# A change to a kernel

A Trainium2 kernel in raw Bass. Each change is traced through the code before it is run; then its result is given, and at the end why.

## The inputs

From the reference program:

~~~python
kernel_name = 'mk_adaln_ffn_d2_seqx_r4_91ae7b'
~~~

The reference program's inputs, by name, type and shape:

~~~text
x: float32 [32, 64, 1024]
cond_128: float32 [32, 128]
fside_S_0: float32 [64]
L0_cond_weight: float32 [64, 16, 9]
L0_cond_c_weight: float32 [64, 128]
L0_ffn_W: float32 [1024, 1024]
L0_ffn_b: float32 [1024]
L0_ffn_A: float32 [64, 1024]
L0_ffn_B: float32 [1024, 64]
L0_ffn_gate_w: float32 [4, 1024]
L0_ffn_gate_b: float32 [4]
L1_cond_W0: float32 [128, 128]
L1_cond_b0: float32 [128]
L1_cond_W1: float32 [128, 128]
L1_cond_b1: float32 [128]
L1_cond_W2: float32 [128, 8]
L1_cond_b2: float32 [8]
L1_cond_weight: float32 [8, 64, 64, 1]
L1_cond_bias_k: float32 [8, 64]
L1_ffn_W_base: float32 [1024, 1024]
L1_ffn_b_base: float32 [1024]
L1_ffn_W_router: float32 [8, 1024]
L1_ffn_b_router: float32 [8]
L1_ffn_lora_A: float32 [8, 1024, 16]
L1_ffn_lora_B: float32 [8, 16, 1024]
~~~

## The kernel

This version passes the check below. Parts that the changes do not touch are left out, as marked.

~~~python
from contextlib import ExitStack
import numpy as np
import concourse.bass as bass
from concourse import mybir
F32 = mybir.dt.float32
F32R = mybir.dt.float32r
ALU = mybir.AluOpType
ACT = mybir.ActivationFunctionType
AX_X = mybir.AxisListType.X
P = 128
NB, CH, D = 32, 64, 1024
TILES = NB * CH // P
PAIRS = TILES // 2
NCH = D // P
HK = NCH // 2
BANK = 512
GROUPS, TAPS, PAD = 4, 9, 4
GC = CH // GROUPS
POS = P // GC
QB = D // POS
QX = QB + 1
TOEP = 2 * POS + POS - 1
RANK = 64
RANKS = (8, 16, 32, 64)
HID0 = RANK + len(RANKS)
BIAS_HI, BIAS_LO = 64, 96
ROWS0 = BIAS_LO + 1
# ... lines 28 to 33 stand in the diff
HMAX, PMAX = max(HALF), max(PLAIN)
A11, A12, A21, A22 = range(4)
S1, S2, S3, S4 = range(4)
B11, T3, B21, B22, T1, T2, T4 = range(7)
B12 = T3
SLOTS = 7
P1, P2, P3, P4, P5, P6, P7 = range(7)
SUMS_AT = (T1, T3, T4, T2)
T_AT = {i: SUMS_AT.index(i) for i in SUMS_AT}
# ... lines 43 to 59 left out
AGG_PAIR, PREP_FIRST, PREP_LAST = 2, 3, 6
def layer(g):
    return g // PAIRS
def build(nc, x, xblk, toep, wcat0, bcat0, bias0, wcat1, bcat1, b_base, pack, rows, mixw, bias_k, out):
# ... lines 64 to 71 left out
    ts_d = scratch("ts_scratch", (4, P, HK, HMAX))
    with ExitStack() as ctx:
# ... lines 74 to 79 left out
        with (nc.sbuf_tensor("wb_raw", [P, SLOTS, HK, HMAX], F32) as wb_raw,
              nc.sbuf_tensor("wp_raw", [P, NCH, PMAX], F32) as wp_raw,
              nc.sbuf_tensor("lb_raw", [P, D], F32) as lb_raw):
            pass
        wb_lo = sb("wb_lo", [P, SLOTS, HK, HMAX], F32R)
        wp_lo = sb("wp_lo", [P, NCH, PMAX], F32R)
        lb_lo = sb("lb_lo", [P, D], F32R)
        wb_hi = sb("wb_hi", [P, SLOTS, HK, HMAX], F32R)
# ... lines 88 to 95 left out
        bbase = filt[:, :, :].rearrange("p g c -> p (g c)")
# ... lines 97 to 102 left out
        bias_raw = mixw_sb[:, :, :].rearrange("p m c -> p (m c)")
# ... lines 104 to 125 left out
        with nc.sbuf_tensor("w_raw", [P, NCH, W0COLS], F32) as w_raw:
# ... lines 127 to 130 left out
        b_x, b_y, b_z, b_w = bank("b_x"), bank("b_y"), bank("b_z"), bank("b_w")
        b_p = [bank("b_p0"), bank("b_p1")]
        b_m, b_u = bank("b_m"), bank("b_u")
        s_pk, s_rw, s_bk, s_mixw = sem("s_pk"), sem("s_rw"), sem("s_bk"), sem("s_mixw")
        s_filt = [sem(f"s_filt{g}") for g in range(GROUPS)]
        s_lb, s_bias0, s_bbase = sem("s_lb"), sem("s_bias0"), sem("s_bbase")
# ... lines 137 to 141 left out
        slot_loaded = [sem(f"slot_loaded{i}") for i in range(SLOTS)]
        wp_loaded, lb_loaded = sem("wp_loaded"), sem("lb_loaded")
        ctx_stored, aggb_stored, agg_stored = sem("ctx_stored"), sem("aggb_stored"), sem("agg_stored")
        prep_raw, prep_stored = sem("prep_raw"), sem("prep_stored")
        whi_done, wlo_done = sem("whi_done"), sem("wlo_done")
        t_sum = sem("t_sum")
        thi_done = [sem(f"thi_done{i}") for i in range(SLOTS)]
        tlo_done = [sem(f"tlo_done{i}") for i in range(SLOTS)]
        lbhi_done, lblo_done, bias_split = sem("lbhi_done"), sem("lblo_done"), sem("bias_split")
        ahi_done = [sem(f"ahi_done{i}") for i in range(4)]
        alo_done = [sem(f"alo_done{i}") for i in range(4)]
        s_sum = sem("s_sum")
        shi_done = [sem(f"shi_done{i}") for i in range(4)]
        slo_done = [sem(f"slo_done{i}") for i in range(4)]
# ... lines 156 to 161 left out
        mix_done, sum_done = sem("mix_done"), sem("sum_done")
        dense0_done = sem("dense0_done")
        pl_done = sem("pl_done")
        p_done = [sem(f"p{i + 1}_done") for i in range(7)]
        c11_done, c12_done, c21_done, c22_done = sem("c11_done"), sem("c12_done"), sem("c21_done"), sem("c22_done")
        q_done = [sem("q0_done"), sem("q1_done")]
        took_p1, took_p5, took_u2, took_w = sem("took_p1"), sem("took_p5"), sem("took_u2"), sem("took_w")
        fin11, fin12, fin21, fin22 = sem("fin11"), sem("fin12"), sem("fin21"), sem("fin22")
        finq = [sem("finq0"), sem("finq1")]
        x_biased = [sem(f"x_biased{q}") for q in range(4)]
        gate_op, gate_max, exp_done = sem("gate_op"), sem("gate_max"), sem("exp_done")
        gated, ut_done = sem("gated"), sem("ut_done")
        consts = sem("consts")
# ... lines 175 to 181 left out
        LAST = 2 * PAIRS - 1
        GATE0, GATE1 = 7, 6
        N_CONSTS = 9 + EXP
        CONVS = 2 * TILES
        def hi(part):
            return part.bitcast(F32)
        def region(q, l):
            return q // 2, *((0, HALF[l]) if q % 2 == 0 else (HALF[l], D))
        def slot_b(part, i, l):
            return part[:, i, :, 0:HALF[l]]
        def raw_block(kc, i):
            h = HALF[0]
            return w_raw[:, kc + HK * (i // 2), h * (i % 2):h * (i % 2) + h]
        def prep_block(i):
            return praw[:, HMAX * i:HMAX * i + HMAX]
        def slot_part(part, i, n):
            return part[:, i, HK // 2 * n:HK // 2 * (n + 1), 0:HALF[1]]
        def plain_part(part, n):
# ... lines 200 to 217 stand in the diff
            def load_blocks(T):
                if T < TILES:
                    sp.dma_start(blk[T % 2][:, :], xblk[T]).then_inc(blk_loaded[T % 2], 16)
                elif T < 2 * TILES:
                    sp.dma_start(blk[T % 2][:, 0:D], x1_t[T - TILES]).then_inc(blk_loaded[T % 2], 16)
            def load_rows(g):
                if g <= LAST:
                    l = layer(g)
                    src = (ctx_d, aggb_d)[l].rearrange("(g n) c -> g (n c)", n=4)[g - PAIRS * l]
# ... lines 227 to 246 left out
            for g in range(GROUPS):
                src = bass.AP(toep.tensor, g * GC * TOEP * GC, [[TOEP * GC, GC], [GC, POS], [1, 2 * P]])
# ... lines 249 to 290 left out
            sp.wait_ge(fin22, 1)
            sp.wait_ge(finq[1], 1)
            store_x(3, 0)
            stored(2, 0)
            load_x(2, 1)
# ... lines 296 to 310 stand in the diff
                    sp.wait_ge(fin22, g)
                    sp.wait_ge(finq[1], g)
                    store_x(3, g - 1)
                    sp.wait_ge(fin12, g)
                    store_x(1, g - 1)
                    stored(3, g - 1)
                    stored(1, g - 1)
# ... lines 318 to 327 stand in the diff
                if g == AGG_PAIR + 1:
# ... lines 329 to 355 stand in the diff
                    if g == PAIRS - 2:
                        sp.wait_ge(agg_stored, 16)
                    load_agg(g + 2)
# ... lines 359 to 365 stand in the diff
                if g < LAST and not turns:
                    load_x(2, g + 1)
            sp.wait_ge(fin22, LAST + 1)
            sp.wait_ge(finq[1], LAST + 1)
            store_x(3, LAST)
            sp.wait_ge(fin12, LAST + 1)
# ... lines 372 to 376 left out
        def _(pool):
# ... lines 378 to 389 left out
            pool.memset(keep[:, 0:1], 1.0).then_inc(consts, 1)
            pool.wait_ge(consts, N_CONSTS - 3)
            pool.memset(hi(ut_lo[RANK:P, :, :]), 0.0).then_inc(consts, 1)
            pool.wait_ge(consts, N_CONSTS - 2)
            pool.memset(hi(ut_lo[BIAS_HI:BIAS_HI + 1, :, :]), 1.0).then_inc(consts, 1)
            pool.wait_ge(consts, N_CONSTS - 1)
# ... lines 396 to 401 stand in the diff
                pool.wait_ge(t_sum, 4 * kc + 2)
# ... lines 403 to 425 stand in the diff
                pool.wait_ge(alo_done[A11], g + 1)
                pool.wait_ge(s_sum, n + 1)
                pool.tensor_tensor(mixed[:, A21, :, :], mixed[:, A11, :, :], mixed[:, A21, :, :], ALU.subtract).then_inc(s_sum, 1)
                pool.wait_ge(s_sum, n + 2)
                pool.tensor_tensor(mixed[:, A11, :, :], mixed[:, A22, :, :], mixed[:, A11, :, :], ALU.subtract).then_inc(s_sum, 1)
                pool.wait_ge(alo_done[A12], g + 1)
                pool.wait_ge(s_sum, n + 3)
                pool.tensor_tensor(mixed[:, A12, :, :], mixed[:, A12, :, :], mixed[:, A11, :, :], ALU.subtract).then_inc(s_sum, 1)
# ... lines 434 to 440 stand in the diff
                pool.tensor_tensor(prep_block(3), prep_block(3), prep_block(0), ALU.subtract).then_inc(prep_sum, 1)
                pool.wait_ge(prep_sum, n + 3)
                pool.tensor_tensor(prep_block(2), prep_block(2), prep_block(3), ALU.subtract).then_inc(prep_sum, 1)
            def split_slot(i):
                pool.wait_ge(slot_hi[i], 2)
                pool.tensor_tensor(slot_part(wb_lo, i, 1), slot_part(wb_raw, i, 1), hi(slot_part(wb_hi, i, 1)),
                                   ALU.subtract).then_inc(slot_lo[i], 1)
            def split_plain():
                pool.wait_ge(plain_hi, 2)
                pool.tensor_tensor(plain_part(wp_lo, 1), plain_part(wp_raw, 1), hi(plain_part(wp_hi, 1)),
                                   ALU.subtract).then_inc(plain_lo, 1)
            def split_rank():
                pool.wait_ge(rank_hi, 2)
                pool.tensor_tensor(rank_part(lb_lo, 1), rank_part(lb_raw, 1), hi(rank_part(lb_hi, 1)),
                                   ALU.subtract).then_inc(rank_lo, 1)
            def add_base(q, g):
                if PAIRS <= g <= LAST:
# ... lines 458 to 465 stand in the diff
                    pool.memset(praw[:, :], 0.0).then_inc(agg_zero, 1)
                if PREP_FIRST <= g <= PREP_LAST:
# ... lines 468 to 485 stand in the diff
                    add_base(1, g)
                if g + 1 != PAIRS:
                    add_base(0, g + 1)
                if g < LAST:
                    sums(g + 1)
        @block.scalar
        def _(act):
# ... lines 493 to 500 left out
            def split_t(i, kc):
                act.wait_ge(t_sum, 4 * kc + T_MADE[i])
                act.copy(wb_hi[:, i, kc, 0:HALF[0]], raw_block(kc, T_AT[i])).then_inc(thi_done[i], 1)
# ... lines 504 to 507 left out
            def split_a(op, g):
                T = 2 * g + op // 2
                if layer(g) == 0:
                    act.wait_ge(sum_done, 2 * T + 2)
                else:
                    act.wait_ge(sum_done, 2 * T + 1 + op % 2)
                a_free(act, op, g)
                act.copy(a_hi[:, op, :, :], mixed[:, op, :, :]).then_inc(ahi_done[op], 1)
# ... lines 516 to 524 stand in the diff
                act.copy(s_hi[:, i, :, :], mixed[:, S_AT[i], :, :]).then_inc(shi_done[i], 1)
            def split_ut(T):
                s, g = T % 2, T // 2
                act.wait_ge(ut_done, T + 1)
                if g > 0:
                    act.wait_ge((c12_done, c22_done)[s], g)
                act.copy(ut_hi[:, s, :], b_u[:, P * s:P * s + P]).then_inc(uthi_done, 1)
                if T < TILES:
                    act.copy(ut_lo[0:RANK, s, :], b_u[0:RANK, P * s:P * s + P]).then_inc(uthi_second, 1)
            def gate_exp(T):
                if T < TILES:
                    act.wait_ge(gate_max, T + 1)
                    act.activation(ex[:, :], sc[:, 0:4], ACT.Exp, bias=st[:, 0:1],
                                   accum_out=st[:, 1:2]).then_inc(exp_done, 1)
            def prep_load(g):
# ... lines 540 to 543 left out
                kc = g - PREP_FIRST
# ... lines 545 to 547 left out
            def prep_store(g):
                kc = g - PREP_FIRST
# ... lines 550 to 552 left out
            def place_kernels(half):
                act.wait_ge(agg_zero, 1)
                act.wait_ge(agg_mm, half + 1)
                src = b_m[:, :].rearrange("p (o t) -> p t o", t=TILES)
                dst = praw[:, :].rearrange("p (t n o) -> p t n o", t=TILES, n=2)
# ... lines 558 to 563 stand in the diff
                    act.copy(slot_part(wb_hi, i, n), slot_part(wb_raw, i, n)).then_inc(slot_hi[i], 1)
            def split_plain():
                act.wait_ge(wp_loaded, 16)
                for n in range(2):
                    act.copy(plain_part(wp_hi, n), plain_part(wp_raw, n)).then_inc(plain_hi, 1)
            def split_rank():
                act.wait_ge(lb_loaded, 16)
                for n in range(2):
                    act.copy(rank_part(lb_hi, n), rank_part(lb_raw, n)).then_inc(rank_hi, 1)
# ... lines 573 to 583 left out
            for k in range(2, NCH):
                split_w(k)
            split_a(A21, 0)
            split_a(A22, 0)
            act.wait_ge(s_lb, 16)
# ... lines 589 to 651 stand in the diff
                if g == AGG_PAIR:
                    place_kernels(1)
        @block.vector
        def _(dve):
# ... lines 656 to 664 left out
            def split_t(i, kc):
                dve.wait_ge(thi_done[i], kc + 1)
                dve.tensor_tensor(wb_lo[:, i, kc, 0:HALF[0]], raw_block(kc, T_AT[i]), hi(wb_hi[:, i, kc, 0:HALF[0]]),
                                  ALU.subtract).then_inc(tlo_done[i], 1)
            def split_slot(i):
                dve.wait_ge(slot_hi[i], 1)
                dve.tensor_tensor(slot_part(wb_lo, i, 0), slot_part(wb_raw, i, 0), hi(slot_part(wb_hi, i, 0)),
                                  ALU.subtract).then_inc(slot_lo[i], 1)
            def split_plain():
                dve.wait_ge(plain_hi, 1)
                dve.tensor_tensor(plain_part(wp_lo, 0), plain_part(wp_raw, 0), hi(plain_part(wp_hi, 0)),
                                  ALU.subtract).then_inc(plain_lo, 1)
            def split_rank():
                dve.wait_ge(rank_hi, 1)
                dve.tensor_tensor(rank_part(lb_lo, 0), rank_part(lb_raw, 0), hi(rank_part(lb_hi, 0)),
                                  ALU.subtract).then_inc(rank_lo, 1)
# ... lines 681 to 699 stand in the diff
                src = mix_bank(T, n)
                if T < TILES:
                    row = ctx_row[:, s:s + 1, CH * n:CH * n + CH].to_broadcast([P, POS, CH])
                    dst = mixed[:, 2 * s:2 * s + 2, :, CH * n:CH * n + CH].rearrange("p q a c -> p (q a) c")
                    dve.tensor_tensor(dst, src[:, :].rearrange("p (a c) -> p a c", c=CH), row, ALU.add).then_inc(sum_done, 1)
                else:
                    row = ctx_row[:, s:s + 1, :].to_broadcast([P, HK, P])
                    dve.tensor_tensor(mixed[:, 2 * s + n, :, :], src[:, :].rearrange("p (a c) -> p a c", c=P), row,
                                      ALU.add).then_inc(sum_done, 1)
            def split_a(op, g):
                dve.wait_ge(ahi_done[op], g + 1)
                dve.tensor_tensor(a_lo[:, op, :, :], mixed[:, op, :, :], hi(a_hi[:, op, :, :]),
# ... lines 712 to 718 stand in the diff
                s = T % 2
                src = b_u[:, P * s:P * s + P]
                dve.wait_ge(uthi_done, T + 1)
                if T < TILES:
                    dve.tensor_tensor(ut_hi[RANK:P, s, :], src[RANK:P, :], hi(ut_hi[RANK:P, s, :]),
                                      ALU.subtract).then_inc(utlo_done, 1)
                else:
                    dve.tensor_tensor(ut_lo[:, s, :], src, hi(ut_hi[:, s, :]), ALU.subtract).then_inc(utlo_done, 1)
            def gate0(T):
# ... lines 728 to 778 left out
            def take(src, q, g, done):
                l = layer(g)
                s, a, _ = region(q, l)
                b = a + HALF[l]
                if l == 0:
                    dve.wait_ge(x_loaded[q], 16 * (g + 1))
                else:
                    dve.wait_ge(x_biased[q], g - PAIRS + 1)
                dve.tensor_tensor(xs[s][:, a:b], src[:, 0:HALF[l]], xs[s][:, a:b], ALU.add).then_inc(done, 1)
            def take_plain(s, g):
                l = layer(g)
                q = 2 * s + 1
                if l == 0:
                    dve.wait_ge(x_loaded[q], 16 * (g + 1))
                else:
                    dve.wait_ge(x_biased[q], g - PAIRS + 1)
                dve.wait_ge(q_done[s], g + 1)
                dve.tensor_tensor(xs[s][:, 2 * HALF[l]:D], b_p[s][:, 0:REST[l]], xs[s][:, 2 * HALF[l]:D],
                                  ALU.add).then_inc(finq[s], 1)
# ... lines 798 to 840 left out
            split_a(A21, 0)
            split_a(A22, 0)
            dve.wait_ge(aggb_mm, 1)
            dve.tensor_copy(aggb_sb[:, :], b_u[0:NB, 3 * P:3 * P + CH]).then_inc(aggb_copied, 1)
            dve.wait_ge(consts, N_CONSTS)
# ... lines 846 to 863 stand in the diff
            sum_mix(3, 0)
            split_ut(1)
# ... lines 866 to 900 stand in the diff
                if g == PAIRS - 1:
                    split_plain()
# ... lines 903 to 919 stand in the diff
                if g < LAST:
                    sum_mix(2 * g + 3, 1)
                dve.wait_ge(c21_done, g + 1)
                take(b_w, 2, g, took_w)
                take_plain(1, g)
# ... lines 925 to 942 stand in the diff
        @block.tensor
        def _(pe):
            def conv_half(T, n, dst_bank, between=None):
                s = T % 2
                pe.wait_ge(blk_loaded[s], 16 * (T // 2) + 16)
                for g in range(GROUPS):
                    at = (n * GROUPS + g) * QX
# ... lines 950 to 989 left out
            def product(g, n, dst_bank, x_hi, x_lo, i, first=True):
# ... lines 991 to 995 left out
                for k in range(HK):
                    pe.matmul(dst, x_hi[:, k, :], w_hi[:, k, :], start=(first and k == 0), stop=False,
                              skip_group_check=not first)
                    pe.matmul(dst, x_hi[:, k, :], w_lo[:, k, :], start=False, stop=False, skip_group_check=not first)
                    ins = pe.matmul(dst, x_lo[:, k, :], w_hi[:, k, :], start=False, stop=(k == HK - 1),
                                    skip_group_check=not first)
                ins.then_inc(p_done[n], 1)
# ... lines 1003 to 1009 stand in the diff
                pe.wait_ge(gated, 4 * T + 4)
                if T > 0:
                    pe.wait_ge(utlo_done, T)
                    pe.wait_ge(uthi_second, min(T, TILES))
                pe.transpose(b_u[:, P * s:P * s + P], u_sb[:, s, :], ident[:, :]).then_inc(ut_done, 1)
            def lora(T, dst_bank, a, b, done):
# ... lines 1016 to 1028 left out
            def mlp(m, rhs):
                w = pk[:, PK_W0 + EMB * m:PK_W0 + EMB * (m + 1)]
                pe.matmul(b_u[:, NB * m:NB * m + NB], w, rhs, start=True, stop=True).then_inc(mlp_mm, 1)
# ... lines 1032 to 1039 stand in the diff
                         (banks[1][:, 0:h], wb_hi[:, i, kc, 0:h], wb_lo[:, i, kc, 0:h]),
# ... lines 1041 to 1061 stand in the diff
            mlp(0, pk[:, PK_C:PK_C + NB])
            for n in range(5):
                c = pk[:, PK_C:PK_C + NB] if n == 0 else pk[:, PK_C + n - 1:PK_C + n].to_broadcast([P, P])
                ins = pe.matmul(b_z[0:NB if n == 0 else P, CH * n:CH * n + CH], c, pk[:, PK_CW:PK_CW + CH],
# ... lines 1066 to 1074 left out
            conv_half(0, 1, b_w)
            pe.wait_ge(consts, 3)
            pe.wait_ge(att_op, 5)
            pe.transpose(b_u[:, 2 * P:2 * P + NB], att_rep[:, :, :].rearrange("b o k -> b (o k)"),
# ... lines 1079 to 1122 stand in the diff
                for m in range(MIXES // 2):
# ... lines 1124 to 1137 stand in the diff
                if g == AGG_PAIR + 1:
                    pe.wait_ge(agg_read, 4)
                if g < LAST:
                    pe.wait_ge(sum_done, 2 * (t2 + 1))
# ... lines 1142 to 1162 stand in the diff
                product_s(g, P5, b_y, S1, T1)
                if g == PAIRS:
                    pe.wait_ge(rank_lo, 2)
                lora(t1, b_z, 0, h, c11_done)
                lora(t1, b_p[0], 2 * h, D, q_done[0])
                if g == AGG_PAIR:
# ... lines 1169 to 1191 stand in the diff
                lora(t1, b_y, h, 2 * h, c12_done)
_OUT = (NB, CH, D)
def _layout(inp):
# ... lines 1195 to 1203 left out
    wcat1 = np.concatenate([a["L1_ffn_W_base"], lora_a, a["L1_ffn_W_router"]]).T
    wcat1 = wcat1.reshape(NCH, P, W1COLS).transpose(1, 0, 2)
# ... lines 1206 to 1230 left out
~~~

## The check

Each version is built for the chip and then run in the instruction-level simulator with its race detector on. The run must end, and the outputs must be finite and agree with the reference within bounds. A version can fail by a data race, a semaphore race, a deadlock, NaN or inf, wrong values, a read of memory that it has not written, or a refusal by the build. The simulator fills memory that was never written with NaN and refuses most reads of bytes that still belong to an earlier tile.

## Change 1, to the kernel above

~~~diff
--- before.py
+++ after.py
@@ -28,6 +28,7 @@
 EXP, ER = 8, 16
 HID1 = EXP * ER + EXP
 W0COLS, W1COLS = D + HID0, D + HID1
+FULL = 2
 HALF = (432, 464)
 PLAIN = (W0COLS - 2 * HALF[0], W1COLS - 2 * HALF[1])
 REST = (D - 2 * HALF[0], D - 2 * HALF[1])
@@ -200,18 +201,20 @@
             return part[:, HK * n:HK * (n + 1), 0:PLAIN[1]]
         def rank_part(part, n):
             return part[:, D // 2 * n:D // 2 * (n + 1)]
+        def made(g):
+            return g - FULL + 1
         def a_free(eng, op, g):
-            if g == 1:
-                eng.wait_ge(dense0_done, 1 + op // 2)
-            elif g > 1:
+            if 1 <= g <= FULL:
+                eng.wait_ge(dense0_done, 2 * g - 1 + op // 2)
+            elif g > FULL:
                 if op == A11:
-                    eng.wait_ge(p_done[P1], g - 1)
+                    eng.wait_ge(p_done[P1], made(g - 1))
                 if op == A12:
-                    eng.wait_ge(p_done[P2], g - 1)
+                    eng.wait_ge(p_done[P2], made(g - 1))
                 if op == A21:
                     eng.wait_ge(pl_done, 2 * g)
                 if op == A22:
-                    eng.wait_ge(p_done[P4], g - 1)
+                    eng.wait_ge(p_done[P4], made(g - 1))
         S_ORDER = (S1, S3, S2, S4)
         @block.sync
         def _(sp):
@@ -296,15 +299,6 @@
             stored(3, 0)
             load_x(3, 1)
             sp.wait_ge(aggb_stored, 16)
-            def load_slot(i, product):
-                sp.wait_ge(p_done[product], PAIRS - 1)
-                if i in SUMS_AT:
-                    src = ts_d[SUMS_AT.index(i)]
-                else:
-                    first = HK * (i in (B21, B22))
-                    at = HALF[1] * (i == B22)
-                    src = wcat1[:, first:first + HK, at:at + HALF[1]]
-                sp.dma_start(slot_b(wb_raw, i, 1), src).then_inc(slot_loaded[i], 16)
             for g in range(1, LAST + 1):
                 turns = g == PAIRS - 1
                 if g > 1:
@@ -318,10 +312,6 @@
                     if g == PAIRS:
                         for q in (0, 3, 1, 2):
                             load_x(q, g)
-                        sp.wait_ge(c12_done, g)
-                        sp.wait_ge(c22_done, g)
-                        sp.dma_start(lb_raw[:, :], bcat1).then_inc(lb_loaded, 16)
-                        load_slot(B22, P3)
                     else:
                         load_x(3, g)
                         load_x(1, g)
@@ -329,27 +319,14 @@
                     sp.wait_ge(agg_read, 4)
                     sp.dma_start(agg_d.rearrange("t p c -> p t c"),
                                  praw[:, :].rearrange("p (t c) -> p t c", c=P)).then_inc(agg_stored, 16)
-                if turns:
-                    sp.wait_ge(mix_done, 2 * TILES)
-                    sp.dma_start(bbase, b_base.partition_broadcast(P)).then_inc(s_bbase, 16)
-                    sp.wait_ge(pl_done, 2 * PAIRS)
-                    sp.dma_start(wp_raw[:, :, 0:PLAIN[1]], wcat1[:, :, 2 * HALF[1]:]).then_inc(wp_loaded, 16)
-                    sp.wait_ge(prep_stored, 16 * (PREP_LAST - PREP_FIRST + 1))
-                    load_slot(B11, P1)
-                    load_slot(B21, P2)
                 if g < LAST:
                     sp.wait_ge(mix_done, 2 * (2 * g + 2) + 2)
                     load_blocks(2 * g + 4)
-                if turns:
-                    load_slot(T4, P4)
-                    load_slot(T1, P5)
                 sp.wait_ge(fin11, g + 1)
                 store_x(0, g)
                 stored(0, g)
                 if g < LAST and not turns:
                     load_x(0, g + 1)
-                if turns:
-                    load_slot(T2, P6)
                 if g < LAST:
                     sp.wait_ge(mix_done, 2 * (2 * g + 3) + 2)
                     load_blocks(2 * g + 5)
@@ -359,7 +336,7 @@
                     sp.wait_ge(sum_done, 2 * (2 * g + 3) + 2)
                     load_rows(g + 2)
                 if turns:
-                    load_slot(T3, P7)
+                    sp.dma_start(bbase, b_base.partition_broadcast(P)).then_inc(s_bbase, 16)
                 sp.wait_ge(fin21, g + 1)
                 store_x(2, g)
                 stored(2, g)
@@ -396,6 +373,7 @@
             pool.memset(hi(ut_lo[BIAS_LO:BIAS_LO + 1, :, :]), 1.0).then_inc(consts, 1)
             pool.wait_ge(consts, N_CONSTS)
             pool.wait_ge(wlo_done, 2 * NCH)
+            pool.wait_ge(alo_done[A22], 2)
             for kc in range(HK):
                 pool.tensor_tensor(raw_block(kc, 0), raw_block(kc, 1), raw_block(kc, 0), ALU.subtract).then_inc(t_sum, 1)
                 pool.tensor_tensor(raw_block(kc, 1), raw_block(kc, 3), raw_block(kc, 1), ALU.subtract).then_inc(t_sum, 1)
@@ -403,23 +381,8 @@
                 pool.tensor_tensor(raw_block(kc, 3), raw_block(kc, 3), raw_block(kc, 0), ALU.subtract).then_inc(t_sum, 1)
                 pool.wait_ge(t_sum, 4 * kc + 3)
                 pool.tensor_tensor(raw_block(kc, 2), raw_block(kc, 2), raw_block(kc, 3), ALU.subtract).then_inc(t_sum, 1)
-                if kc == 0:
-                    pool.wait_ge(t_sum, 4)
-                    pool.wait_ge(lbhi_done, 2)
-                    pool.tensor_tensor(lb_lo[BIAS_LO:ROWS0, :], bias_raw[BIAS_LO:ROWS0, :], hi(lb_lo[BIAS_LO:ROWS0, :]),
-                                       ALU.subtract).then_inc(bias_split, 1)
-                    pool.wait_ge(bias_split, 1)
-            def split_t(i, kc):
-                pool.wait_ge(thi_done[i], kc + 1)
-                pool.tensor_tensor(wb_lo[:, i, kc, 0:HALF[0]], raw_block(kc, T_AT[i]), hi(wb_hi[:, i, kc, 0:HALF[0]]),
-                                   ALU.subtract).then_inc(tlo_done[i], 1)
-            for kc in range(HK // 2, HK):
-                for i in (T1, T2, T4):
-                    split_t(i, kc)
-            for kc in range(HK // 2, HK):
-                split_t(T3, kc)
             def sums(g):
-                n = 4 * (g - 1)
+                n = 4 * (g - FULL)
                 pool.wait_ge(alo_done[A21], g + 1)
                 pool.wait_ge(alo_done[A22], g + 1)
                 pool.tensor_tensor(mixed[:, A22, :, :], mixed[:, A21, :, :], mixed[:, A22, :, :], ALU.add).then_inc(s_sum, 1)
@@ -434,7 +397,7 @@
             def prep(g):
                 n = 4 * (g - PREP_FIRST)
                 pool.wait_ge(prep_raw, 32 * (g - PREP_FIRST + 1))
-                pool.wait_ge(p_done[P5], g)
+                pool.wait_ge(p_done[P5], made(g))
                 pool.tensor_tensor(prep_block(0), prep_block(1), prep_block(0), ALU.subtract).then_inc(prep_sum, 1)
                 pool.tensor_tensor(prep_block(1), prep_block(3), prep_block(1), ALU.subtract).then_inc(prep_sum, 1)
                 pool.wait_ge(prep_sum, n + 2)
@@ -458,8 +421,8 @@
                     s, a, b = region(q, 1)
                     pool.wait_ge(x_loaded[q], 16 * (g + 1))
                     pool.tensor_tensor(xs[s][:, a:b], xs[s][:, a:b], bbase[:, a:b], ALU.add).then_inc(x_biased[q], 1)
-            sums(1)
-            for g in range(1, LAST + 1):
+            sums(FULL)
+            for g in range(FULL, LAST + 1):
                 if g == AGG_PAIR:
                     for i in (T1, T2, T3, T4):
                         pool.wait_ge(tlo_done[i], HK)
@@ -468,18 +431,20 @@
                     prep(g)
                 if g == PAIRS - 1:
                     split_plain()
-                    for i in (B11, B21, T4, T1):
+                    for i in (B11, B21, T4):
                         split_slot(i)
                 if g == PAIRS:
-                    split_slot(T2)
-                    split_slot(T3)
+                    pool.wait_ge(gated, 4 * (2 * g + 2))
                     pool.wait_ge(s_bbase, 16)
                     add_base(0, g)
+                    split_slot(T1)
+                    split_slot(T2)
                     split_rank()
                     add_base(3, g)
+                    split_slot(T3)
                     add_base(1, g)
+                    split_slot(B22)
                     add_base(2, g)
-                    split_slot(B22)
                 else:
                     add_base(2, g)
                     add_base(3, g)
@@ -516,9 +481,9 @@
             S_AT = {S1: A22, S2: A11, S3: A21, S4: A12}
             S_USER = {S1: P5, S2: P6, S3: P7, S4: P3}
             def split_s(i, g):
-                act.wait_ge(s_sum, 4 * (g - 1) + S_ORDER.index(i) + 1)
-                if g > 1:
-                    act.wait_ge(p_done[S_USER[i]], g - 1)
+                act.wait_ge(s_sum, 4 * (g - FULL) + S_ORDER.index(i) + 1)
+                if g > FULL:
+                    act.wait_ge(p_done[S_USER[i]], made(g - 1))
                 else:
                     for t in (T1, T2, T3, T4):
                         act.wait_ge(tlo_done[t], HK)
@@ -558,6 +523,16 @@
                 for n in range(2):
                     rows_ = slice(CH * n, CH * n + CH)
                     act.copy(dst[rows_, :, n, CH // 2 * half:CH // 2 * (half + 1)], src[rows_]).then_inc(agg_read, 1)
+            def load_slot(i, product):
+                act.wait_ge(p_done[product], made(PAIRS - 1))
+                if i in SUMS_AT:
+                    act.wait_ge(prep_stored, 16 * (PREP_LAST - PREP_FIRST + 1))
+                    src = ts_d[SUMS_AT.index(i)]
+                else:
+                    first = HK * (i in (B21, B22))
+                    at = HALF[1] * (i == B22)
+                    src = wcat1[:, first:first + HK, at:at + HALF[1]]
+                act.dma_start(slot_b(wb_raw, i, 1), src).then_inc(slot_loaded[i], 16)
             def split_slot(i):
                 act.wait_ge(slot_loaded[i], 16)
                 for n in range(2):
@@ -589,63 +564,86 @@
             act.copy(lb_hi[:, :], xs[1][:, :]).then_inc(lbhi_done, 1)
             act.wait_ge(s_bias0, 16)
             act.copy(lb_lo[BIAS_HI:ROWS0, :], bias_raw[BIAS_HI:ROWS0, :]).then_inc(lbhi_done, 1)
+            act.wait_ge(consts, N_CONSTS)
             gate_exp(0)
-            for i in (T1, T2, T4):
-                split_t(i, 0)
-            act.wait_ge(consts, N_CONSTS)
             split_ut(0)
-            for kc in (1, 2):
-                for i in (T1, T2, T4):
-                    split_t(i, kc)
             gate_exp(1)
-            for i in (T1, T2, T4):
-                split_t(i, 3)
             split_a(A11, 1)
             split_a(A12, 1)
             split_ut(1)
-            act.wait_ge(dense0_done, 2)
+            split_a(A21, 1)
+            split_a(A22, 1)
+            for kc in (0, 1):
+                for i in (T1, T2, T4):
+                    split_t(i, kc)
+            gate_exp(2)
+            split_ut(2)
+            for kc in (2, 3):
+                for i in (T1, T2, T4):
+                    split_t(i, kc)
+            gate_exp(3)
+            split_a(A11, 2)
+            split_a(A12, 2)
+            split_ut(3)
+            act.wait_ge(dense0_done, 4)
             for kc in range(HK):
                 split_t(T3, kc)
-            split_a(A21, 1)
-            split_a(A22, 1)
-            for g in range(1, LAST + 1):
+            split_a(A21, 2)
+            split_a(A22, 2)
+            split_s(S1, 2)
+            split_s(S3, 2)
+            for g in range(FULL, LAST + 1):
+                split_s(S2, g)
+                split_s(S4, g)
+                gate_exp(2 * g)
+                gate_exp(2 * g + 1)
+                if g == PAIRS - 1:
+                    act.wait_ge(pl_done, 2 * PAIRS)
+                    act.dma_start(wp_raw[:, :, 0:PLAIN[1]], wcat1[:, :, 2 * HALF[1]:]).then_inc(wp_loaded, 16)
+                    load_slot(B11, P1)
+                if g == PAIRS:
+                    load_slot(B22, P3)
+                    act.wait_ge(c12_done, PAIRS)
+                    act.wait_ge(c22_done, PAIRS)
+                    act.dma_start(lb_raw[:, :], bcat1).then_inc(lb_loaded, 16)
+                    split_slot(T1)
+                split_ut(2 * g)
+                if g < LAST:
+                    split_a(A11, g + 1)
+                if g == PAIRS - 1:
+                    load_slot(B21, P2)
+                if g == PAIRS:
+                    split_slot(T2)
+                if g < LAST:
+                    split_a(A12, g + 1)
                 if PREP_FIRST <= g <= PREP_LAST:
                     prep_load(g)
-                if g > 1:
-                    split_s(S2, g)
-                    split_s(S4, g)
-                gate_exp(2 * g)
-                gate_exp(2 * g + 1)
-                if g == 1:
-                    for i in S_ORDER:
-                        split_s(i, g)
-                if g == PAIRS:
-                    split_slot(T2)
-                    split_slot(T3)
-                split_ut(2 * g)
-                if g == PAIRS:
-                    split_rank()
-                if g < LAST:
-                    split_a(A11, g + 1)
-                    split_a(A12, g + 1)
+                if g == PAIRS - 1:
+                    split_plain()
                 split_ut(2 * g + 1)
                 if g == AGG_PAIR:
                     place_kernels(0)
                 if g == PAIRS - 1:
-                    split_plain()
+                    load_slot(T4, P4)
                     split_slot(B11)
+                    load_slot(T1, P5)
                     split_slot(B21)
+                if g == PAIRS:
+                    split_rank()
+                    split_slot(T3)
+                if g < LAST:
+                    split_a(A21, g + 1)
+                if g == PAIRS - 1:
                     split_slot(T4)
+                    load_slot(T2, P6)
                 if g == PAIRS:
                     split_slot(B22)
-                if g < LAST:
-                    split_a(A21, g + 1)
-                if g == PAIRS - 1:
-                    split_slot(T1)
                 if g < LAST:
                     split_a(A22, g + 1)
                 if PREP_FIRST <= g <= PREP_LAST:
                     prep_store(g)
+                if g == PAIRS - 1:
+                    load_slot(T3, P7)
                 if g < LAST:
                     split_s(S1, g + 1)
                     split_s(S3, g + 1)
@@ -681,19 +679,17 @@
             def mix_bank(T, n):
                 if T < 2:
                     return (b_m, b_w)[n]
-                if T == 2:
-                    return (b_m, b_x)[n]
-                if T == 3:
-                    return (b_y, b_m)[n]
+                if T < 2 * FULL + 2:
+                    return ((b_m, b_x), (b_y, b_m))[T % 2][n]
                 return ((b_m, b_y), (b_m, b_z))[T % 2][n]
             def sum_mix(T, n):
                 s, g = T % 2, T // 2
-                if g == 1:
-                    dve.wait_ge(alo_done[2 * s], 1)
-                    dve.wait_ge(alo_done[2 * s + 1], 1)
-                elif g > 1:
+                if 1 <= g <= FULL:
+                    dve.wait_ge(alo_done[2 * s], g)
+                    dve.wait_ge(alo_done[2 * s + 1], g)
+                elif g > FULL:
                     for i in ((S2, S4), (S1, S3))[s]:
-                        dve.wait_ge(slo_done[i], g - 1)
+                        dve.wait_ge(slo_done[i], made(g - 1))
                 if g > 0:
                     dve.wait_ge(ctx_loaded, 16 * g)
                 dve.wait_ge(mix_done, 2 * T + n + 1)
@@ -712,7 +708,7 @@
                                   ALU.subtract).then_inc(alo_done[op], 1)
             S_AT = {S1: A22, S2: A11, S3: A21, S4: A12}
             def split_s(i, g):
-                dve.wait_ge(shi_done[i], g)
+                dve.wait_ge(shi_done[i], made(g))
                 dve.tensor_tensor(s_lo[:, i, :, :], mixed[:, S_AT[i], :, :], hi(s_hi[:, i, :, :]),
                                   ALU.subtract).then_inc(slo_done[i], 1)
             def split_ut(T):
@@ -846,18 +842,19 @@
             gate0(0)
             dve.wait_ge(lbhi_done, 1)
             dve.tensor_tensor(lb_lo[0:RANK, :], xs[1][0:RANK, :], hi(lb_hi[0:RANK, :]), ALU.subtract).then_inc(lblo_done, 1)
+            dve.wait_ge(lbhi_done, 2)
+            dve.tensor_tensor(lb_lo[BIAS_LO:ROWS0, :], bias_raw[BIAS_LO:ROWS0, :], hi(lb_lo[BIAS_LO:ROWS0, :]),
+                              ALU.subtract).then_inc(bias_split, 1)
             split_ut(0)
-            for i in (T1, T2, T4):
-                split_t(i, 0)
-            dve.wait_ge(c11_done, 1)
-            take(b_x, 0, 0, fin11)
-            dve.wait_ge(c12_done, 1)
-            take(b_y, 1, 0, fin12)
-            take_plain(0, 0)
+            def finish(s, g):
+                dve.wait_ge((c11_done, c21_done)[s], g + 1)
+                take((b_x, b_z)[s], 2 * s, g, (fin11, fin21)[s])
+                dve.wait_ge((c12_done, c22_done)[s], g + 1)
+                take((b_y, b_w)[s], 2 * s + 1, g, (fin12, fin22)[s])
+                take_plain(s, g)
+            finish(0, 0)
             gate0(1)
             sum_mix(2, 0)
-            for i in (T1, T2, T4):
-                split_t(i, 1)
             sum_mix(2, 1)
             split_a(A11, 1)
             split_a(A12, 1)
@@ -866,35 +863,49 @@
             sum_mix(3, 1)
             split_a(A21, 1)
             split_a(A22, 1)
-            dve.wait_ge(c21_done, 1)
-            take(b_z, 2, 0, fin21)
-            dve.wait_ge(c22_done, 1)
-            take(b_w, 3, 0, fin22)
-            take_plain(1, 0)
-            split_t(T3, 0)
-            split_t(T3, 1)
-            for g in range(1, LAST + 1):
-                if g > 1:
-                    split_s(S2, g)
-                    split_s(S4, g)
+            finish(1, 0)
+            for i in (T1, T2, T4):
+                split_t(i, 0)
+            gate0(2)
+            for i in (T1, T2, T4):
+                split_t(i, 1)
+            split_ut(2)
+            for i in (T1, T2, T4):
+                split_t(i, 2)
+            finish(0, 1)
+            gate0(3)
+            sum_mix(4, 0)
+            sum_mix(4, 1)
+            split_a(A11, 2)
+            split_a(A12, 2)
+            sum_mix(5, 0)
+            split_ut(3)
+            sum_mix(5, 1)
+            split_a(A21, 2)
+            split_a(A22, 2)
+            finish(1, 1)
+            for i in (T1, T2, T4):
+                split_t(i, 3)
+            for kc in range(HK):
+                split_t(T3, kc)
+            split_s(S1, 2)
+            split_s(S3, 2)
+            for g in range(FULL, LAST + 1):
+                split_s(S2, g)
+                split_s(S4, g)
                 gate(2 * g)
                 gate(2 * g + 1)
-                if g == 1:
-                    for i in S_ORDER:
-                        split_s(i, g)
                 if g == PAIRS:
                     split_slot(T1)
-                    split_slot(T2)
-                dve.wait_ge(p_done[P1], g)
+                dve.wait_ge(p_done[P1], made(g))
                 take(b_x, 0, g, took_p1)
                 if g < LAST:
                     sum_mix(2 * g + 2, 0)
                 split_ut(2 * g)
+                if g == PAIRS:
+                    split_slot(T2)
                 if g < LAST:
                     sum_mix(2 * g + 2, 1)
-                if g == PAIRS:
-                    split_slot(T3)
-                if g < LAST:
                     split_a(A11, g + 1)
                     split_a(A12, g + 1)
                 split_ut(2 * g + 1)
@@ -903,17 +914,20 @@
                     split_slot(B11)
                 if g == PAIRS:
                     split_rank()
-                dve.wait_ge(p_done[P5], g)
+                    split_slot(T3)
+                dve.wait_ge(p_done[P5], made(g))
                 take(b_y, 3, g, took_p5)
                 dve.wait_ge(c11_done, g + 1)
-                dve.wait_ge(took_p1, g)
+                dve.wait_ge(took_p1, made(g))
                 take(b_z, 0, g, fin11)
                 take_plain(0, g)
                 if g == PAIRS - 1:
                     split_slot(B21)
+                if g == PAIRS:
+                    split_slot(B22)
                 if g < LAST:
                     sum_mix(2 * g + 3, 0)
-                dve.wait_ge(p_done[P6], g)
+                dve.wait_ge(p_done[P6], made(g))
                 take(b_x, 1, g, took_u2)
                 if g == PAIRS - 1:
                     split_slot(T4)
@@ -925,18 +939,16 @@
                 if g < LAST:
                     split_a(A21, g + 1)
                     split_a(A22, g + 1)
-                if g == PAIRS:
-                    split_slot(B22)
-                dve.wait_ge(p_done[P7], g)
-                dve.wait_ge(took_w, g)
+                dve.wait_ge(p_done[P7], made(g))
+                dve.wait_ge(took_w, made(g))
                 take(b_x, 2, g, fin21)
                 if g < LAST:
                     split_s(S1, g + 1)
                 dve.wait_ge(c22_done, g + 1)
-                dve.wait_ge(took_p5, g)
+                dve.wait_ge(took_p5, made(g))
                 take(b_x, 3, g, fin22)
                 dve.wait_ge(c12_done, g + 1)
-                dve.wait_ge(took_u2, g)
+                dve.wait_ge(took_u2, made(g))
                 take(b_y, 1, g, fin12)
                 if g < LAST:
                     split_s(S3, g + 1)
@@ -1003,7 +1015,7 @@
             def product_a(g, n, dst_bank, op, i, first=True):
                 product(g, n, dst_bank, a_hi[:, op, :, :], a_lo[:, op, :, :], i, first)
             def product_s(g, n, dst_bank, op, i, first=True):
-                pe.wait_ge(slo_done[op], g)
+                pe.wait_ge(slo_done[op], made(g))
                 product(g, n, dst_bank, s_hi[:, op, :, :], s_lo[:, op, :, :], i, first)
             def turn_u(T):
                 s = T % 2
@@ -1032,8 +1044,12 @@
             def keep_warm(count):
                 for _ in range(count):
                     pe.matmul(b_y[:, 0:P], ones[:, :], ones[:, :], start=True, stop=True)
-            def dense0(s, k, banks):
+            first = (b_p[0], b_x, b_y)
+            second = (b_p[1], b_z, b_w)
+            def dense0(T, k):
+                s, g = T % 2, T // 2
                 op, kc, h = 2 * s + k // HK, k % HK, HALF[0]
+                banks = (first, second)[s]
                 i = (B11, B21)[k // HK]
                 x_hi, x_lo = a_hi[:, op, kc, :], a_lo[:, op, kc, :]
                 parts = ((banks[0][:, 0:PLAIN[0]], wp_hi[:, k, 0:PLAIN[0]], wp_lo[:, k, 0:PLAIN[0]]),
@@ -1041,21 +1057,54 @@
                          (banks[2][:, 0:h], wb_hi[:, i + 1, kc, 0:h], wb_lo[:, i + 1, kc, 0:h]))
                 last = k == NCH - 1
                 if kc == 0:
-                    pe.wait_ge(ahi_done[op], 1)
-                pe.wait_ge(whi_done, 2 * k + 2)
+                    pe.wait_ge(ahi_done[op], g + 1)
+                if T == 0:
+                    pe.wait_ge(whi_done, 2 * k + 2)
                 for dst, w_hi, _ in parts:
                     pe.matmul(dst, x_hi, w_hi, start=(k == 0), stop=False)
-                pe.wait_ge(wlo_done, 2 * k + 2)
+                if T == 0:
+                    pe.wait_ge(wlo_done, 2 * k + 2)
                 for dst, _, w_lo in parts:
                     pe.matmul(dst, x_hi, w_lo, start=False, stop=False)
                 if kc == 0:
-                    pe.wait_ge(alo_done[op], 1)
+                    pe.wait_ge(alo_done[op], g + 1)
                 for n, (dst, w_hi, _) in enumerate(parts):
                     ins = pe.matmul(dst, x_lo, w_hi, start=False, stop=last)
                     if last and n == 0:
                         ins.then_inc(pl_done, 1)
                 if last:
                     ins.then_inc(dense0_done, 1)
+            def rank0(T):
+                h, s = HALF[0], T % 2
+                banks = (first, second)[s]
+                lora(T, banks[1], 0, h, (c11_done, c21_done)[s])
+                lora(T, banks[2], h, 2 * h, (c12_done, c22_done)[s])
+                lora(T, banks[0], 2 * h, D, q_done[s])
+            def second_tile(g):
+                t1, t2 = 2 * g, 2 * g + 1
+                if g > 0:
+                    pe.wait_ge(fin21, g)
+                    pe.wait_ge(fin22, g)
+                    pe.wait_ge(finq[1], g)
+                for k in range(5):
+                    dense0(t2, k)
+                turn_u(t1)
+                dense0(t2, 5)
+                if g == 0:
+                    pe.wait_ge(lblo_done, 1)
+                    pe.wait_ge(bias_split, 1)
+                rank0(t1)
+                for k in range(6, NCH):
+                    dense0(t2, k)
+                conv_half(t1 + 2, 0, b_m)
+                pe.wait_ge(fin11, g + 1)
+                conv_half(t1 + 2, 1, b_x)
+                pe.wait_ge(fin12, g + 1)
+                conv_half(t2 + 2, 0, b_y)
+                turn_u(t2)
+                pe.wait_ge(sum_done, 2 * (t1 + 2) + 1)
+                conv_half(t2 + 2, 1, b_m)
+                rank0(t2)
             pe.wait_ge(consts, 1)
             keep_warm(WARM)
             pe.wait_ge(s_pk, 16)
@@ -1079,44 +1128,26 @@
                          ident[0:NB, 0:NB]).then_inc(att_t, 1)
             keep_warm(WARM_WEIGHTS)
             pe.wait_ge(ctx_sum, 2)
-            first = (b_p[0], b_x, b_y)
-            second = (b_p[1], b_z, b_w)
             for k in range(3):
-                dense0(0, k, first)
+                dense0(0, k)
             pe.wait_ge(s_bk, 16)
             pe.wait_ge(att_copied, 1)
             pe.matmul(b_u[0:NB, 3 * P:3 * P + CH], att_all[0:KMIX, :], bk[:, :], start=True, stop=True).then_inc(aggb_mm, 1)
-            dense0(0, 3, first)
+            dense0(0, 3)
             pe.wait_ge(sum_done, 2)
             conv_half(1, 0, b_m)
             conv_half(1, 1, b_w)
             for k in range(4, NCH):
-                dense0(0, k, first)
+                dense0(0, k)
             pe.wait_ge(sum_done, 4)
             pe.wait_ge(aggb_copied, 1)
-            for k in range(5):
-                dense0(1, k, second)
-            turn_u(0)
-            dense0(1, 5, second)
-            pe.wait_ge(lblo_done, 1)
-            pe.wait_ge(bias_split, 1)
-            h = HALF[0]
-            lora(0, b_x, 0, h, c11_done)
-            lora(0, b_y, h, 2 * h, c12_done)
-            lora(0, b_p[0], 2 * h, D, q_done[0])
-            for k in range(6, NCH):
-                dense0(1, k, second)
-            conv_half(2, 0, b_m)
-            pe.wait_ge(fin11, 1)
-            conv_half(2, 1, b_x)
-            pe.wait_ge(fin12, 1)
-            conv_half(3, 0, b_y)
-            turn_u(1)
-            pe.wait_ge(sum_done, 5)
-            conv_half(3, 1, b_m)
-            lora(1, b_z, 0, h, c21_done)
-            lora(1, b_w, h, 2 * h, c22_done)
-            lora(1, b_p[1], 2 * h, D, q_done[1])
+            second_tile(0)
+            pe.wait_ge(sum_done, 7)
+            pe.wait_ge(finq[0], 1)
+            for k in range(NCH):
+                dense0(2, k)
+            pe.wait_ge(sum_done, 8)
+            second_tile(1)
             def aggregate(half):
                 pe.wait_ge(s_mixw, 16)
                 pe.wait_ge(att_diag_done, 2)
@@ -1124,14 +1155,14 @@
                     ins = pe.matmul(b_m[:, m * P:(m + 1) * P], mixw_sb[:, MIXES // 2 * half + m, :],
                                     att_diag[:, :, :].rearrange("p o t -> p (o t)"), start=True, stop=True)
                 ins.then_inc(agg_mm, 1)
-            for g in range(1, LAST + 1):
+            for g in range(FULL, LAST + 1):
                 l = layer(g)
                 h = HALF[l]
                 t1, t2 = 2 * g, 2 * g + 1
                 plain(t1)
                 plain(t2)
-                if g == 1:
-                    pe.wait_ge(sum_done, 6)
+                if g == FULL:
+                    pe.wait_ge(sum_done, 4 * FULL + 2)
                 else:
                     pe.wait_ge(fin22, g)
                 product_a(g, P1, b_x, A11, B11)
@@ -1142,21 +1173,23 @@
                     mixture(t1 + 2, 0, b_m)
                 turn_u(t1)
                 pe.wait_ge(sum_done, 2 * (t2 + 1))
+                if g == FULL:
+                    pe.wait_ge(fin21, g)
                 product_a(g, P2, b_z, A12, B21)
                 pe.wait_ge(fin12, g)
                 if g < LAST:
                     mixture(t1 + 2, 1, b_y)
                 turn_u(t2)
-                if g == 1:
+                if g == FULL:
                     pe.wait_ge(tlo_done[T4], HK)
-                    pe.wait_ge(fin22, 1)
-                else:
-                    pe.wait_ge(took_w, g - 1)
+                    pe.wait_ge(fin22, g)
+                else:
+                    pe.wait_ge(took_w, made(g - 1))
                 product_a(g, P4, b_w, A22, T4)
                 if g == AGG_PAIR:
                     pe.wait_ge(sum_done, 2 * (t1 + 2) + 1)
                     aggregate(0)
-                if g == 1:
+                if g == FULL:
                     pe.wait_ge(tlo_done[T1], HK)
                 if g < LAST:
                     pe.wait_ge(sum_done, 2 * (t1 + 2) + 2)
@@ -1169,23 +1202,23 @@
                     pe.wait_ge(agg_read, 2)
                 if g < LAST:
                     mixture(t2 + 2, 0, b_m)
-                if g == 1:
+                if g == FULL:
                     pe.wait_ge(tlo_done[T2], HK)
-                pe.wait_ge(took_p1, g)
+                pe.wait_ge(took_p1, made(g))
                 product_s(g, P6, b_x, S2, T2, first=False)
                 if g < LAST:
                     pe.wait_ge(fin11, g + 1)
                     mixture(t2 + 2, 1, b_z)
                 lora(t2, b_w, 0, h, c21_done)
                 lora(t2, b_p[1], 2 * h, D, q_done[1])
-                if g == 1:
+                if g == FULL:
                     pe.wait_ge(tlo_done[T3], HK)
-                pe.wait_ge(took_u2, g)
+                pe.wait_ge(took_u2, made(g))
                 product_s(g, P7, b_x, S3, T3, first=False)
                 if g == AGG_PAIR:
                     pe.wait_ge(sum_done, 2 * (t2 + 2) + 1)
                     aggregate(1)
-                pe.wait_ge(took_p5, g)
+                pe.wait_ge(took_p5, made(g))
                 product_s(g, P3, b_y, S4, B22, first=False)
                 pe.wait_ge(fin21, g + 1)
                 lora(t2, b_x, h, 2 * h, c22_done)
~~~

### Trace

1. Inventory, in diff order.
 - `FULL = 2`: pairs 0 and 1 are dense. `made(g) = g - 1` counts products.
 - `a_free`: new thresholds on `dense0_done` and `p_done`.
 - sync: `load_slot` and the wp, lb and slot loads leave; the `bbase` load moves later.
 - pool: waits `alo_done[A22]` 2; loses the bias split and its T splits; the loop starts at 2; at g=8 it waits `gated` and reorders `split_slot`/`add_base`.
 - scalar: `split_s` thresholds, `load_slot` DMAs, a new prologue, a new order of slot splits.
 - vector: mix banks for T<6, `sum_mix` waits, bias split, `finish`, all T splits, moved slot splits.
 - tensor: `dense0(T, k)`, `rank0`, `second_tile`, a loop from 2, and `took_*`/`slo_done` through `made`.

2. Constants: TILES=16, PAIRS=8, LAST=15, HK=4. Products run from pair 2, so after pair g each `p_done` reads g-1 = `made(g)`. `a_free` for g=1 waits `dense0_done` 1 or 2, for g=2 3 or 4, for g=3 `p_done` >= `made(2)` = 1. `pl_done` is 2 per pair in both forms, so `2 * g` holds.

3. Are the banks of the second dense pair free? `dense0(2, k)` writes b_p0, b_x and b_y. `sum_done` 7 covers `sum_mix(2,1)` on b_x and `sum_mix(3,0)` on b_y; `finq[0]` 1 covers b_p0. `dense0(3)` waits fin21, fin22 and finq[1] at 1. `conv_half(4, 0, b_m)` follows `sum_done` 8, the b_x half follows fin11 2, the b_y half fin12 2, and the second b_m half `sum_done` 9. `mix_bank` gives T=4 (b_m, b_x) and T=5 (b_y, b_m): the same banks.

4. Entry to pair 2: P1 into b_x waits `sum_done` 10, which is `sum_mix(4,1)`. P2 into b_z gets fin21 2 from the new line. P4 into b_w gets fin22 2.

5. Can the T sums destroy or stall anything? Pool waits `alo_done[A22]` 2, raised by DVE's `split_a(A22, 1)`, which stands before every DVE `split_t`; ACT's `split_t` comes after its own `split_a(A22, 1)`. No cycle. DVE makes T1, T2, T4 for kc 0 to 3 and T3 for 4 trips, so `tlo_done` reaches HK. T3 overwrites slot B12 only after `dense0_done` 4.

6. `gate0(2)` needs `gate_exp(2)`, which on ACT follows the splits of kc 0 and 1; these wait only for `t_sum`. `split_ut(2)` needs `turn_u(2)`, which PE issues after `rank0(1)`; the Trainium skill says matmuls complete in program order, so the old `ut_hi` readers are finished.

7. The bias split on DVE: `lbhi_done` 2 precedes it, all its operands start at partition 96, and `bias_split` still reaches 1. ACT raises `lbhi_done` before any wait on DVE's gate. This closes.

8. Does `store_x(1, 1)` see the plain columns? In `finish`, fin12 precedes finq[0], but sync waits `finq[1]` 2 first, raised later on the FIFO vector queue.

9. `bbase` over `filt`: the removed wait was `mix_done` 32. At g=7 sync has already passed `mix_done` 2*17+2 = 36.

10. Turn pair g=7 on ACT: wp waits `pl_done` 16; `load_slot` waits `made(7)` = 6. B11 and B21 are split before `split_a(A21, 8)`, which waits `sum_done` 2*17+1 = 35. DVE runs `split_slot(B21)` before `sum_mix(17, 0)`; its `slot_hi[B21]` comes from ACT ahead of that wait. T4: DVE's split stands after `sum_mix(17, 0)`, ACT's after `split_a(A21, 8)`. No cycle.

11. Pair g=8, first half. Pool waits `gated` 4*18 = 72, the value after T=17, then s_bbase, then `add_base(0, 8)` before its T1 split. DVE does its gates, `split_slot(T1)`, `take(b_x, 0)`, `sum_mix(18, 0)` (`sum_done` 37), `split_ut(16)`, `split_slot(T2)`. ACT does T1, `split_ut(16)`, `split_a(A11, 9)` (waits 37), T2, then `split_a(A12, 9)` (waits 38). DVE's T2 needs ACT's T2, which needs only 37. That is consistent.

12. Pair g=8, second half. Can DVE's moved B22 split be fed? DVE order after fin11:
 `take_plain(0, g)`; `if g == PAIRS: split_slot(B22)`; `if g < LAST: sum_mix(2 * g + 3, 0)`.
 The split begins with `dve.wait_ge(slot_hi[i], 1)`. The only printed raise of `slot_hi[B22]` is ACT's `split_slot`.
 ACT order: `split_rank()`, `split_slot(T3)`, `split_a(A21, g + 1)`, then `if g == PAIRS: split_slot(B22)`.

13. What does `split_a(A21, 9)` wait for? op=2, T = 2*9 + 1 = 19, layer(9) = 1, so `act.wait_ge(sum_done, 2 * T + 1 + op % 2)` is 39. `sum_mix(T, n)` is increment 2T+n+1; T=18 gives 37 and 38, and `sum_mix(19, 0)` gives 39. On DVE that call stands after `split_slot(B22)`.

14. So ACT holds at `sum_done` 39 before raising `slot_hi[B22]`, and DVE holds at `slot_hi[B22]` 1 before raising `sum_done` to 39. Could another raiser break this? `sum_done` is raised in `sum_mix` alone in the printed lines, and the other thresholds (36 = 2*17+2, PE's `2 * (t2 + 1)`) agree with exactly two per tile. In the earlier version DVE split B22 after both `split_a` calls, behind the 39 increment. The move crosses ACT's order.

15. Could an earlier fault pre-empt it? DVE reaches this point once fin11 of pair 8 is taken: rank_lo 2 needs Pool's and DVE's rank splits, and ACT's `split_rank` stands before `split_a(A21, 9)`. `x_biased[3]` comes after Pool's rank split. All are reachable. `prep_load` moved behind `split_a(A12, g+1)` in pairs 3 to 6; that wait needs no prep result.

16. Weighing: the dense second pair, the bank hand-overs and the moved loads close on the printed waits. The cycle of steps 12 to 14 holds on every schedule, as both queues are in order. The forecast is a hang in pair 8, with ACT and DVE waiting on each other and Pool and PE stopping behind them.

Verdict before the run: it deadlocks (chance of passing: 3 in 100).

### Result

The version deadlocked.

~~~text
DeadlockException: Deadlock detected!
simulate(): machine quiescent with 9 timeline(s) still parked — deadlock:
  Core 0: DVE waits for ACT, ACT waits for DVE.
  Core 0: DVE is stuck at I-2538 (TensorTensor, kernel.py:669): slot_hi3 (Sem189) is 0 and must be >= 1. ACT I-1243 (TensorCopy, kernel.py:539) would add 1, but comes 2 instructions after I-1240, where ACT is stuck; 1 more instruction would add to it.
  Core 0: ACT is stuck at I-1240 (EventSemaphore, just before kernel.py:480): sum_done (Sem205) is 38 and must be >= 39. DVE I-2543 (TensorTensor, kernel.py:703) would add 1, but comes 3 instructions after I-2538, where DVE is stuck; 25 more instructions would add to it.
  Core 0: SP is stuck at I-288 (DMACopy, kernel.py:230): sum_done (Sem205) is 38 and must be >= 40. DVE I-2543 (TensorTensor, kernel.py:703) would add 1, but comes 3 instructions after I-2538, where DVE is stuck; 25 more instructions would add to it.
  Core 0: PE is stuck at I-5350 (EventSemaphore, just before kernel.py:1009): took_u2 (Sem223) is 6 and must be >= 7. DVE I-2546 (TensorTensor, kernel.py:783) would add 1, but comes 5 instructions after I-2538, where DVE is stuck; 7 more instructions would add to it.
  Core 0: PL is stuck at I-650 (TensorTensor, kernel.py:409): slot_hi3 (Sem189) is 0 and must be >= 2. ACT I-1243 (TensorCopy, kernel.py:539) would add 1, but comes 2 i
~~~

## Trying a fix

Steps 12 to 14 found it: DVE is stuck for `slot_hi3`, slot B22, at 0 instead of 1, ACT for `sum_done` 38 instead of 39. The repair must put `sum_mix(19, 0)` first; only DVE's early `split_slot(B22)` needs moving. The Pool line is cut.

~~~diff
--- before.py
+++ after.py
@@ -924,8 +924,8 @@
                 if g == PAIRS - 1:
                     split_slot(B21)
+                if g < LAST:
+                    sum_mix(2 * g + 3, 0)
                 if g == PAIRS:
                     split_slot(B22)
-                if g < LAST:
-                    sum_mix(2 * g + 3, 0)
                 dve.wait_ge(p_done[P6], made(g))
                 take(b_x, 1, g, took_u2)
~~~

PE is already past `mixture(19, 0)`, so DVE can raise `sum_done` to 39. ACT then makes both halves of B22, DVE and Pool follow, and `x_biased[2]` comes before DVE needs it. P6 waits only for earlier takes, and `took_u2` follows the split. No count or space changes. The remaining risk is a race or wrong value in pair 8 or later, which the hang hid; the printed waits show none. Chance of passing: 86 in 100.

The patched version passed the check.

The run confirms that the cycle is gone and no second fault was behind it; the patched version was not run on a chip. The patch cures the fault and gives up only DVE's B22 split ahead of `sum_mix(19, 0)`. "The repair must" is too strong: ACT's `split_slot(B22)` ahead of `split_a(A21, g + 1)` would serve too. "P6 waits only for earlier takes" is false: `product_s` also waits for `slo_done`. That DVE can go on to raise `sum_done` to 39 rests partly on the body of `mixture`, which is left out; the pass bears it out.

## Why change 1 failed

The deciding rule comes from the code and the message: each queue stops at its first unmet wait. The Trainium skill calls the ScalarE and VectorE queues strict FIFO and lists unsatisfiable semaphore waits as a cause of hangs, so a chip would hang too (not run). Before the change, ACT split B22 ahead of `split_a(A21, g + 1)`, and DVE split it after both of its `split_a` calls. The cycle needs both moves.

The trace in hindsight. The forecast was right, and by the real cause. Steps 12 to 14 decided it and hold, and so do the values recounted in steps 11 and 13.

Step 14 is incomplete. It says "The move crosses ACT's order", but the change also moved ACT's B22 split behind `split_a(A21, g + 1)`, which step 14 does not mention. The result settles that pair 8 is reached and that no earlier fault stops the run. Step 15 rests partly on scalar and tensor code that is left out (the bodies of `prep_load` and `lora`), and the pass of the patched version bears it out.

To carry over. When a change reorders a hand-over between two in-order engine queues, on either side or on both, list each queue's waits and increments around it with their values, and check that the producer's increment is not behind a wait that the consumer satisfies only after the hand-over.
